# Reordering of the bias-table branch, the score/value pipeline and the grouped QKV projections across PE, ACT and DVE in the fused attention + FFN kernel

A Trainium2 kernel in raw Bass, reviewed for correctness before it was run.

## The reference

~~~python
import numpy as np
import jax
import jax.numpy as jnp
def _softmax(x, axis=-1):
    return jax.nn.softmax(x, axis=axis)
def _gelu(x):
    return jax.nn.gelu(x, approximate=True)
def _silu(x):
    return jax.nn.silu(x)
def _sigmoid(x):
    return jax.nn.sigmoid(x)
def _layernorm(x, axis=-1, eps=1e-05):
    m = jnp.mean(x, axis=axis, keepdims=True)
    v = jnp.var(x, axis=axis, keepdims=True)
    return (x - m) / jnp.sqrt(v + eps)
def _scatter_add(tgt, idx, src, axis=0):
    return tgt.at[idx].add(src)
def _segment_sum(src, seg, n):
    return jax.ops.segment_sum(src, seg, n)
kernel_name = 'mk_adaln_ffn_d1_seqx_r8_3cc887'
def setup_inputs(seed: int=0):
    np.random.seed(seed)
    _w = jnp.asarray
    def _rec_inputs():
        import jax
        import jax.numpy as jnp
        _rk = jax.random.key(seed)
        x = -0.0002928 + 1 * jax.random.normal(jax.random.fold_in(_rk, 1), (4, 256, 128), jnp.float32)
        _lenS = 256 - jax.random.randint(jax.random.fold_in(_rk, 7), (4,), 0, max(1, 256 // 4) + 1, jnp.int32)
        _lenS2 = 256 - jax.random.randint(jax.random.fold_in(_rk, 8), (4,), 0, max(1, 256 // 4) + 1, jnp.int32)
        cond_64 = -0.0184271 + 1.00439 * jax.random.normal(jax.random.fold_in(_rk, 12), (4, 64), jnp.float32)
        _validS = jnp.arange(256)[None, :] < _lenS[:, None]
        _validS2 = jnp.arange(256)[None, :] < _lenS2[:, None]
        _causal = jnp.tril(jnp.ones((256, 256), dtype=bool))
        mask_BxS_bf1 = jnp.ones((4, 256), dtype=bool)
        return (x, cond_64, mask_BxS_bf1)
    x, cond_64, mask_BxS_bf1 = _rec_inputs()
    def _L0_cond_setup():
        import jax, jax.numpy as jnp
        import numpy as np
        DIM = 128
        HEADS = 16
        DIM_HEAD = 64
        SCALE = 8.0
        def ln(x, g, eps=1e-05):
            mean = x.mean(axis=-1, keepdims=True)
            var = ((x - mean) ** 2).mean(axis=-1, keepdims=True)
            return (x - mean) * jax.lax.rsqrt(var + eps) * g
        def l2norm(t):
            n = jnp.maximum(jnp.linalg.norm(t, axis=-1, keepdims=True), 1e-12)
            return t / n
        def rel_pos_bias(n, w0, b0, g0, w1, b1, g1, w2, b2, dtype):
            pos = jnp.arange(-n + 1, n, dtype=dtype)[:, None]
            h = jax.nn.silu(ln(pos @ w0 + b0, g0))
            h = jax.nn.silu(ln(h @ w1 + b1, g1))
            h = h @ w2 + b2
            i = jnp.arange(n)
            idx = i[:, None] - i[None, :] + n - 1
            bias = h[idx]
            return jnp.transpose(bias, (2, 0, 1))
        key = jax.random.key(seed)
        ks = jax.random.split(key, 16)
        b, n = (2, 256)
        inner = HEADS * DIM_HEAD
        s = 0.02
        return {'x': jax.random.normal(ks[0], (b, n, DIM), jnp.float32), 'mask': jnp.ones((b, n), dtype=bool), 'g_norm': jnp.ones((DIM,), jnp.float32), 'Wq': jax.random.normal(ks[1], (DIM, inner), jnp.float32) * s, 'Wkv': jax.random.normal(ks[2], (DIM, 2 * DIM_HEAD), jnp.float32) * s, 'q_scale': jnp.ones((DIM_HEAD,), jnp.float32), 'k_scale': jnp.ones((DIM_HEAD,), jnp.float32), 'null_kv': jax.random.normal(ks[3], (2, DIM_HEAD), jnp.float32), 'null_attn_bias': jax.random.normal(ks[4], (HEADS,), jnp.float32), 'w0': jax.random.normal(ks[5], (1, DIM), jnp.float32) * s, 'b0': jnp.zeros((DIM,), jnp.float32), 'g0': jnp.ones((DIM,), jnp.float32), 'w1': jax.random.normal(ks[6], (DIM, DIM), jnp.float32) * s, 'b1': jnp.zeros((DIM,), jnp.float32), 'g1': jnp.ones((DIM,), jnp.float32), 'w2': jax.random.normal(ks[7], (DIM, HEADS), jnp.float32) * s, 'b2': jnp.zeros((HEADS,), jnp.float32), 'Wout': jax.random.normal(ks[8], (inner, DIM), jnp.float32) * s, 'g_out': jnp.ones((DIM,), jnp.float32)}
    _L0_cond_all = _L0_cond_setup()
    _L0_cond_in = {k: v for k, v in _L0_cond_all.items() if k in ('g_norm', 'Wq', 'Wkv', 'q_scale', 'k_scale', 'null_attn_bias', 'w0', 'b0', 'g0', 'w1', 'b1', 'g1', 'w2', 'b2', 'Wout', 'g_out')}
    del _L0_cond_all
    def _L0_ffn_setup():
        import jax, jax.numpy as jnp
        import numpy as np
        DIM = 128
        HEADS = 16
        HD = DIM // HEADS
        M = 32
        E = 4
        K = 2
        HID = 256
        MID = 256
        LB = 0.01
        EPS = 1.1920929e-07
        def _rms(x, w):
            return x * jax.lax.rsqrt(jnp.mean(x * x, axis=-1, keepdims=True) + EPS) * w
        def _gelu(x):
            return jax.nn.gelu(x, approximate=False)
        key = jax.random.key(seed)
        ks = jax.random.split(key, 20)
        d = DIM
        w = lambda k, s: jax.random.normal(k, s, jnp.float32) * 0.02
        return {'x': jax.random.normal(ks[0], (4, 128, d), jnp.float32), 'n1_w': jnp.ones((d,), jnp.float32), 'n2_w': jnp.ones((d,), jnp.float32), 'wq': w(ks[1], (d, d)), 'wk': w(ks[2], (d, d)), 'wv': w(ks[3], (d, d)), 'wo': w(ks[4], (d, d)), 'qn_w': jnp.ones((HD,), jnp.float32), 'kn_w': jnp.ones((HD,), jnp.float32), 'gate_w': w(ks[5], (E, d)), 'e0_up': w(ks[6], (HID, d)), 'e0_down': w(ks[7], (d, HID)), 'e1_w1': w(ks[8], (HID, d)), 'e1_w2': w(ks[9], (HID, d)), 'e1_down': w(ks[10], (d, HID)), 'e2_l1': w(ks[11], (MID, d)), 'e2_l2': w(ks[12], (HID, MID)), 'e2_l3': w(ks[13], (MID, HID)), 'e2_l4': w(ks[14], (d, MID)), 'e3_down': w(ks[15], (d, d)), 'e3_up': w(ks[16], (HID, d)), 'e3_out': w(ks[17], (d, HID))}
    _L0_ffn_all = _L0_ffn_setup()
    _L0_ffn_in = {k: v for k, v in _L0_ffn_all.items() if k in ('n1_w', 'n2_w', 'wq', 'wk', 'wv', 'wo', 'qn_w', 'kn_w', 'gate_w', 'e0_up', 'e0_down', 'e1_w1', 'e1_w2', 'e1_down', 'e2_l1', 'e2_l2', 'e2_l3', 'e2_l4', 'e3_down', 'e3_up', 'e3_out')}
    del _L0_ffn_all
    return {'x': x, 'cond_64': cond_64, 'mask_BxS_bf1': mask_BxS_bf1, 'L0_cond_g_norm': _L0_cond_in['g_norm'], 'L0_cond_Wq': _L0_cond_in['Wq'], 'L0_cond_Wkv': _L0_cond_in['Wkv'], 'L0_cond_q_scale': _L0_cond_in['q_scale'], 'L0_cond_k_scale': _L0_cond_in['k_scale'], 'L0_cond_null_attn_bias': _L0_cond_in['null_attn_bias'], 'L0_cond_w0': _L0_cond_in['w0'], 'L0_cond_b0': _L0_cond_in['b0'], 'L0_cond_g0': _L0_cond_in['g0'], 'L0_cond_w1': _L0_cond_in['w1'], 'L0_cond_b1': _L0_cond_in['b1'], 'L0_cond_g1': _L0_cond_in['g1'], 'L0_cond_w2': _L0_cond_in['w2'], 'L0_cond_b2': _L0_cond_in['b2'], 'L0_cond_Wout': _L0_cond_in['Wout'], 'L0_cond_g_out': _L0_cond_in['g_out'], 'L0_ffn_n1_w': _L0_ffn_in['n1_w'], 'L0_ffn_n2_w': _L0_ffn_in['n2_w'], 'L0_ffn_wq': _L0_ffn_in['wq'], 'L0_ffn_wk': _L0_ffn_in['wk'], 'L0_ffn_wv': _L0_ffn_in['wv'], 'L0_ffn_wo': _L0_ffn_in['wo'], 'L0_ffn_qn_w': _L0_ffn_in['qn_w'], 'L0_ffn_kn_w': _L0_ffn_in['kn_w'], 'L0_ffn_gate_w': _L0_ffn_in['gate_w'], 'L0_ffn_e0_up': _L0_ffn_in['e0_up'], 'L0_ffn_e0_down': _L0_ffn_in['e0_down'], 'L0_ffn_e1_w1': _L0_ffn_in['e1_w1'], 'L0_ffn_e1_w2': _L0_ffn_in['e1_w2'], 'L0_ffn_e1_down': _L0_ffn_in['e1_down'], 'L0_ffn_e2_l1': _L0_ffn_in['e2_l1'], 'L0_ffn_e2_l2': _L0_ffn_in['e2_l2'], 'L0_ffn_e2_l3': _L0_ffn_in['e2_l3'], 'L0_ffn_e2_l4': _L0_ffn_in['e2_l4'], 'L0_ffn_e3_down': _L0_ffn_in['e3_down'], 'L0_ffn_e3_up': _L0_ffn_in['e3_up'], 'L0_ffn_e3_out': _L0_ffn_in['e3_out']}
def reference(x, cond_64, mask_BxS_bf1, L0_cond_g_norm, L0_cond_Wq, L0_cond_Wkv, L0_cond_q_scale, L0_cond_k_scale, L0_cond_null_attn_bias, L0_cond_w0, L0_cond_b0, L0_cond_g0, L0_cond_w1, L0_cond_b1, L0_cond_g1, L0_cond_w2, L0_cond_b2, L0_cond_Wout, L0_cond_g_out, L0_ffn_n1_w, L0_ffn_n2_w, L0_ffn_wq, L0_ffn_wk, L0_ffn_wv, L0_ffn_wo, L0_ffn_qn_w, L0_ffn_kn_w, L0_ffn_gate_w, L0_ffn_e0_up, L0_ffn_e0_down, L0_ffn_e1_w1, L0_ffn_e1_w2, L0_ffn_e1_down, L0_ffn_e2_l1, L0_ffn_e2_l2, L0_ffn_e2_l3, L0_ffn_e2_l4, L0_ffn_e3_down, L0_ffn_e3_up, L0_ffn_e3_out):
    import jax
    import jax.numpy as jnp
    def _L0_cond_ref(x, mask, g_norm, Wq, Wkv, q_scale, k_scale, null_kv, null_attn_bias, w0, b0, g0, w1, b1, g1, w2, b2, Wout, g_out):
        import jax, jax.numpy as jnp
        import numpy as np
        DIM = 128
        HEADS = 16
        DIM_HEAD = 64
        SCALE = 8.0
        def ln(x, g, eps=1e-05):
            mean = x.mean(axis=-1, keepdims=True)
            var = ((x - mean) ** 2).mean(axis=-1, keepdims=True)
            return (x - mean) * jax.lax.rsqrt(var + eps) * g
        def l2norm(t):
            n = jnp.maximum(jnp.linalg.norm(t, axis=-1, keepdims=True), 1e-12)
            return t / n
        def rel_pos_bias(n, w0, b0, g0, w1, b1, g1, w2, b2, dtype):
            pos = jnp.arange(-n + 1, n, dtype=dtype)[:, None]
            h = jax.nn.silu(ln(pos @ w0 + b0, g0))
            h = jax.nn.silu(ln(h @ w1 + b1, g1))
            h = h @ w2 + b2
            i = jnp.arange(n)
            idx = i[:, None] - i[None, :] + n - 1
            bias = h[idx]
            return jnp.transpose(bias, (2, 0, 1))
        b, n, _ = x.shape
        xn = ln(x, g_norm)
        q = (xn @ Wq).reshape(b, n, HEADS, DIM_HEAD).transpose(0, 2, 1, 3)
        kv = xn @ Wkv
        k, v = (kv[..., :DIM_HEAD], kv[..., DIM_HEAD:])
        nk = jnp.broadcast_to(null_kv[0], (b, 1, DIM_HEAD))
        nv = jnp.broadcast_to(null_kv[1], (b, 1, DIM_HEAD))
        k = jnp.concatenate([nk, k], axis=1)
        v = jnp.concatenate([nv, v], axis=1)
        q = l2norm(q) * q_scale
        k = l2norm(k) * k_scale
        sim = jnp.einsum('bhid,bjd->bhij', q, k) * SCALE
        bias = rel_pos_bias(n, w0, b0, g0, w1, b1, g1, w2, b2, q.dtype)
        null_bias = jnp.broadcast_to(null_attn_bias[:, None, None], (HEADS, n, 1))
        attn_bias = jnp.concatenate([null_bias, bias], axis=-1)
        sim = sim + attn_bias
        neg = -jnp.finfo(sim.dtype).max
        causal = jnp.triu(jnp.ones((n, n + 1), dtype=bool), k=2)
        sim = jnp.where(causal, neg, sim)
        m = jnp.pad(mask, ((0, 0), (1, 0)), constant_values=True)[:, None, None, :]
        sim = jnp.where(m, sim, neg)
        attn = jax.nn.softmax(sim, axis=-1)
        out = jnp.einsum('bhij,bjd->bhid', attn, v)
        out = out.transpose(0, 2, 1, 3).reshape(b, n, HEADS * DIM_HEAD)
        return ln(out @ Wout, g_out)
    def _L0_ffn_ref(x, n1_w, n2_w, wq, wk, wv, wo, qn_w, kn_w, gate_w, e0_up, e0_down, e1_w1, e1_w2, e1_down, e2_l1, e2_l2, e2_l3, e2_l4, e3_down, e3_up, e3_out):
        import jax, jax.numpy as jnp
        import numpy as np
        DIM = 128
        HEADS = 16
        HD = DIM // HEADS
        M = 32
        E = 4
        K = 2
        HID = 256
        MID = 256
        LB = 0.01
        EPS = 1.1920929e-07
        def _rms(x, w):
            return x * jax.lax.rsqrt(jnp.mean(x * x, axis=-1, keepdims=True) + EPS) * w
        def _gelu(x):
            return jax.nn.gelu(x, approximate=False)
        B, T, C = x.shape
        h = _rms(x, n1_w)
        heads = lambda w_: (h @ w_.T).reshape(B, T, HEADS, HD).transpose(0, 2, 1, 3)
        q = _rms(heads(wq), qn_w)
        k = _rms(heads(wk), kn_w)
        v = heads(wv)
        scores = jnp.einsum('bhqd,bhkd->bhqk', q, k) * HD ** (-0.5)
        causal = jnp.tril(jnp.ones((T, T), bool))
        scores = jnp.where(causal[None, None], scores, -jnp.inf)
        attn = jax.nn.softmax(scores, axis=-1)
        ao = jnp.einsum('bhqk,bhkd->bhqd', attn, v).transpose(0, 2, 1, 3).reshape(B, T, C) @ wo.T
        ao = ao.at[:, :, :M].set(0.0)
        x = x + ao
        xf = _rms(x, n2_w).reshape(-1, C)
        N = xf.shape[0]
        logits = jnp.nan_to_num(xf @ gate_w.T)
        probs = jax.nn.softmax(logits, axis=-1)
        topv, topi = jax.lax.top_k(probs, K)
        topv = topv / (topv.sum(-1, keepdims=True) + 1e-08)
        wts = jnp.zeros((N, E), x.dtype).at[jnp.arange(N)[:, None], topi].add(topv)
        o0 = _gelu(xf @ e0_up.T) @ e0_down.T
        o1 = jax.nn.silu(xf @ e1_w1.T) * (xf @ e1_w2.T) @ e1_down.T
        o2 = _gelu(_gelu(_gelu(xf @ e2_l1.T) @ e2_l2.T) @ e2_l3.T) @ e2_l4.T
        o3 = _gelu(_gelu(xf @ e3_down.T) @ e3_up.T) @ e3_out.T
        moe = wts[:, 0:1] * o0 + wts[:, 1:2] * o1 + wts[:, 2:3] * o2 + wts[:, 3:4] * o3
        moe = moe.reshape(B, T, C).at[:, :, :M].set(0.0)
        return x + moe
    x = x + _L0_ffn_ref(_L0_cond_ref(x, mask_BxS_bf1, L0_cond_g_norm, L0_cond_Wq, L0_cond_Wkv, L0_cond_q_scale, L0_cond_k_scale, cond_64, L0_cond_null_attn_bias, L0_cond_w0, L0_cond_b0, L0_cond_g0, L0_cond_w1, L0_cond_b1, L0_cond_g1, L0_cond_w2, L0_cond_b2, L0_cond_Wout, L0_cond_g_out), L0_ffn_n1_w, L0_ffn_n2_w, L0_ffn_wq, L0_ffn_wk, L0_ffn_wv, L0_ffn_wo, L0_ffn_qn_w, L0_ffn_kn_w, L0_ffn_gate_w, L0_ffn_e0_up, L0_ffn_e0_down, L0_ffn_e1_w1, L0_ffn_e1_w2, L0_ffn_e1_down, L0_ffn_e2_l1, L0_ffn_e2_l2, L0_ffn_e2_l3, L0_ffn_e2_l4, L0_ffn_e3_down, L0_ffn_e3_up, L0_ffn_e3_out)
    return x
_drawn_inputs = setup_inputs
def setup_inputs(seed=0):
    import zlib
    import numpy as np
    out = dict(_drawn_inputs(seed))
    spreads = {'L0_cond_g_norm': (1.0, 0.2),
     'L0_cond_q_scale': (1.0, 0.2),
     'L0_cond_k_scale': (1.0, 0.2),
     'L0_cond_b0': (0.0, 0.588),
     'L0_cond_g0': (1.0, 0.6),
     'L0_cond_b1': (0.0, 0.389),
     'L0_cond_g1': (1.0, 0.6),
     'L0_cond_b2': (0.0, 0.497),
     'L0_cond_g_out': (1.0, 0.2),
     'L0_ffn_n1_w': (1.0, 0.6),
     'L0_ffn_n2_w': (1.0, 0.6),
     'L0_ffn_qn_w': (1.0, 0.6),
     'L0_ffn_kn_w': (1.0, 0.6)}
    factors = {'L0_ffn_wq': 8.0,
     'L0_ffn_wk': 8.0,
     'L0_ffn_wo': 2.735,
     'L0_ffn_gate_w': 8.0,
     'L0_ffn_e0_up': 8.0,
     'L0_ffn_e0_down': 8.0,
     'L0_ffn_e1_w1': 8.0,
     'L0_ffn_e1_w2': 8.0,
     'L0_ffn_e1_down': 8.0,
     'L0_ffn_e2_l1': 8.0,
     'L0_ffn_e2_l2': 8.0,
     'L0_ffn_e2_l3': 8.0,
     'L0_ffn_e2_l4': 8.0,
     'L0_ffn_e3_down': 8.0,
     'L0_ffn_e3_up': 8.0,
     'L0_ffn_e3_out': 8.0}
    for name, (base, spread) in spreads.items():
        noise = np.random.default_rng([zlib.crc32(name.encode()), seed]).standard_normal(out[name].shape)
        drawn = base * np.exp(spread * noise) if base else spread * noise
        out[name] = jnp.asarray(drawn.astype(out[name].dtype))
    for name, factor in factors.items():
        out[name] = (out[name] * factor).astype(out[name].dtype)
    return out
~~~

## The kernel before

This version passed the check below.

Parts that the change does not touch are left out, as marked.

~~~python
from contextlib import ExitStack
import concourse.bass as bass
from concourse import mybir
F32 = mybir.dt.float32
BF16 = mybir.dt.bfloat16
U8 = mybir.dt.uint8
ALU = mybir.AluOpType
ACT = mybir.ActivationFunctionType
AX = mybir.AxisListType
P = 128
B, S, D = 4, 256, 128
T = S // P
H, DH = 16, 64
M = H // 2
HD = D // H
HID = 256
E = 4
SLOT = (0, 1, 0, 0, 1, 0)
PART_STEPS = 8
GROUPS = ((0, 2 * T, 0), (2 * T, T, 3072), (3 * T, T, 3072))
OFF = 32
DN = D - OFF
KEYS = S + 1
GT = 3 * P
EPS = 1.1920929e-07
FAR = 1e30
ROOM = 60.0
C_GN, C_N1, C_N2, C_QS, C_KS, C_NK, C_QN, C_KN = range(8)
R_GO, R_W0, R_B0, R_G0, R_B1, R_G1 = (D * i for i in range(6))
R_QS, R_KS, R_NV = (6 * D + DH * i for i in range(3))
R_QN, R_KN = 6 * D + 3 * DH, 6 * D + 3 * DH + HD
R_ALL = R_KN + HD
A_KK, A_V, A_W1, A_W2 = 0, P, P + DH, 2 * P + DH
A_Q = A_W2 + H
A_O = A_Q + H * DH
A_ALL = A_O + M * D
W_QKV = 0
W_O = W_QKV + 3 * D
W_G = W_O + DN
# ... lines 40 to 47 left out
W_DN = W_U3 + HID
W_ALL = W_DN + E * 2 * DN
def adaln_ffn(nc, x_d, cols_d, rows_d, small_d, mask_d, wa_d, wb_d, out_d):
    with ExitStack() as ctx:
        def sb(name, shape, dt=F32):
            return ctx.enter_context(nc.sbuf_tensor(name, shape, dt))
        def ps(name, shape):
            return ctx.enter_context(nc.psum_tensor(name, shape, F32))
        def sem(name):
            return ctx.enter_context(nc.semaphore(name))
        table_d = nc.dram_tensor("bias_table", (H, GT), F32, kind="Internal").ap()
        qinv_d = nc.dram_tensor("q_inverse_norms", (B, P, S), F32, kind="Internal").ap()
        null_d = nc.dram_tensor("null_weights", (H, S), F32, kind="Internal").ap()
        zinv_d = nc.dram_tensor("softmax_inverse_sums", (B, P, S), F32, kind="Internal").ap()
# ... lines 62 to 210 left out
        def _(sp):
# ... lines 212 to 214 left out
            sp.dma_start(small[:], small_d).then_inc(s["ld_small"], 16)
            sp.dma_start(wa[:], wa_d).then_inc(s["ld_wa"], 16)
            sp.dma_start(mask_u8[:], mask_d).then_inc(s["ld_mask"], 16)
            sp.dma_start(wb[:], wb_d).then_inc(s["ld_wb"], 16)
# ... lines 219 to 227 left out
            spread_queries(0)
            sp.wait_ge(s["table_ready"], 1)
            sp.dma_start(table_d, table[:]).then_inc(s["table_stored"], 16)
            sp.wait_ge(s["null_ready"], 1)
            sp.dma_start(null_d, null_row[:]).then_inc(s["table_stored"], 16)
            sp.wait_ge(s["table_stored"], 32)
            for e in range(2):
# ... lines 235 to 261 left out
        def _(pool):
# ... lines 263 to 300 left out
            def operands(b):
                pool.wait_ge(s["keo_done"], 2 * (b + 1))
                pool.wait_ge(s["vn_done"], T)
                pool.wait_ge(s["mask_ready"], 1)
                pool.wait_ge(s["qk_chunk"], 6 * b)
# ... lines 306 to 336 left out
            group_rstd(1)
            pool.wait_ge(s["v2_done"], 1)
            values2_in_place(0)
            normalised(B - 1)
            group_rstd(2)
            pool.wait_ge(s["v2_done"], 3)
            with pool.Fori(1, B) as b:
                values2_in_place(b)
            for h in range(2):
                rstd(sum_sq[:], rms_eps, ve_rms[:], rs_rms[:], s["f_stat"], s["f_rstd"], s["f_var"], h)
                pool.wait_ge(s["x3_done"], 2 * (h + 1))
                pool.tensor_tensor(quarter(x, h), quarter(x, h), quarter(x2, h), ALU.add).then_inc(s["xs_ready"], 1)
        @block.scalar
        def _(act):
            nc_ = nc.scalar
            def bias_tanh(layer):
                act.wait_ge(s["bias_tanh_in"], layer + 1)
                nc_.activation(ht, hb, ACT.Tanh, scale=0.5).then_inc(s["bias_tanh"], 1)
            def norms(b):
                def queries(g):
                    act.wait_ge(s["q_proj"], 2 * b + g + 1)
                    nc_.activation(qsq[:, 4 * g:4 * g + 4], halves(sc[:, 1024 * g:1024 * (g + 1)], 4), ACT.Square).then_inc(s["qsq_ready"], 1)
                    nc_.copy(qt[:, b, 4 * g:4 * g + 4], halves(sc[:, 1024 * g:1024 * (g + 1)], 4)).then_inc(s["q_raw"], 1)
                nc_.preload_act_table(ACT.Sqrt)
                queries(0)
                act.wait_ge(s["k_proj"], b + 1)
                nc_.activation(ksq[:, 0:P - 1], oa[:, 0:P - 1], ACT.Square)
                nc_.activation(ksq[:, P:KEYS], oa[:, P:KEYS], ACT.Square).then_inc(s["ksq_ready"], 1)
                act.wait_ge(s["keo_done"], 2 * b)
                nc_.copy(kr[:, 0:P - 1], oa[:, 0:P - 1])
                nc_.copy(kr[:, P:KEYS], oa[:, P:KEYS]).then_inc(s["kr_ready"], 1)
                queries(1)
                act.wait_ge(s["kmax_ready"], b + 1)
                nc_.activation(ksr[:], kmx[:], ACT.Sqrt).then_inc(s["ksqrt_ready"], 1)
                act.wait_ge(s["qmax_ready"], b + 1)
                nc_.activation(qsr[:], qmx[:], ACT.Sqrt).then_inc(s["qsqrt_ready"], 1)
            bias_tanh(0)
            act.wait_ge(s["ld_cols"], 16)
            nc_.copy(kr[:, P - 1:P], cols[:, C_NK:C_NK + 1])
            nc_.activation(ksq[:, P - 1:P], cols[:, C_NK:C_NK + 1], ACT.Square)
            bias_tanh(1)
            norms(0)
            act.wait_ge(s["bias_top"], 1)
            nc_.activation(table[:, P - 1:P - 1 + S], mb[0:H, S:2 * S], ACT.Exp, bias=top[:, 3:4]).then_inc(s["table_ready"], 1)
            nc_.activation(null_row[:], zeros[0:H, :], ACT.Exp, bias=top[:, 0:1]).then_inc(s["null_ready"], 1)
            with act.Fori(1, B) as b:
                norms(b)
            act.wait_ge(s["shifts"], 1)
            nc_.preload_act_table(ACT.Exp)
            def group_read(i):
                first, n, at = GROUPS[i]
                act.wait_ge(s["qkv_done"], i + 1)
                group = halves(banks[:, at:at + 512 * n], n)
                nc_.copy(qk_raw[:, 0:n], group[:, :, 0:2 * D]).then_inc(s["raw_ready"], 1)
                nc_.copy(v2[:, first // T:(first + n) // T].rearrange("p b t h d -> p (b t) (h d)"), group[:, :, 2 * D:3 * D]).then_inc(s["v2_done"], 1)
                act.wait_ge(s["raw_ready"], i + 1)
                nc_.activation(sq2[:, 0:n], qk_raw[:, 0:n], ACT.Square).then_inc(s["sq2_ready"], 1)
            def group_roots(i):
                n = GROUPS[i][1]
                act.wait_ge(s["s64_ready"], i + 1)
                nc_.activation(r64[:, 0:n], v64[:, 0:n], ACT.Sqrt).then_inc(s["r64_ready"], 1)
                nc_.preload_act_table(ACT.Exp)
            def exps(b, last=False):
                def chunk(c):
                    act.wait_ge(s["qk_chunk"], 6 * b + c + 1)
                    if not (isinstance(b, int) and b == 0):
                        act.wait_ge(s["z_done"], 2 * b - 1 + c // 3)
                    nc_.activation(pb[c], sc[:, 1024 * (c % 2):1024 * (c % 2 + 1)], ACT.Exp,
                                   bias=shift1[:, 3:4]).then_inc(s["exp_done"], 1)
                def evacuate(g):
                    act.wait_ge(s["pv_done"], 2 * b + g + 1)
                    act.wait_ge(s["on_ready"], b)
                    nc_.copy(o_raw[:, 4 * g:4 * g + 4], halves(oa, 4)).then_inc(s["o_evac"], 1)
                chunk(0)
                chunk(1)
                act.wait_ge(s["qk_x"], b + 1)
                nc_.activation(px[0:2], mb[0:2, 0:32].rearrange("p (e m q) -> p e m q", e=2, m=M), ACT.Exp,
                               bias=shift1[0:2, 3:4]).then_inc(s["px_exp"], 1)
                chunk(2)
                chunk(3)
                evacuate(0)
                if last:
                    group_read(0)
                chunk(4)
                chunk(5)
                if last:
                    group_roots(0)
                evacuate(1)
            exps(0)
            with act.Fori(1, B - 1) as b:
                exps(b)
            exps(B - 1, True)
            def chunk2(b, c):
                act.wait_ge(s["qk2_chunk"], 6 * b + c + 1)
                if not (isinstance(b, int) and b == 0):
                    act.wait_ge(s["pv2_done"], 2 * b - 1 + c // 3)
                nc_.activation(pb[c], sc[:, 1024 * SLOT[c]:1024 * (SLOT[c] + 1)], ACT.Exp, bias=shift2[:, 3:4]).then_inc(s["exp2_done"], 1)
            def evacuate2(b, g):
                act.wait_ge(s["pv2_done"], 2 * b + g + 1)
                act.wait_ge(s["o2_turned"], b)
                nc_.copy(o2s[:, g], oa[:, 512 * g:512 * (g + 1)]).then_inc(s["o2_evac"], 1)
            def turned(b):
                act.wait_ge(s["ao_turned"], b + 1)
                nc_.copy(aoT[:], tm[:, 0:S]).then_inc(s["aoT_ready"], 1)
            def second_group(b, group=None):
                chunk2(b, 3)
                if group:
                    group_read(group)
                    group_roots(group)
                chunk2(b, 4)
                evacuate2(b, 0)
                chunk2(b, 5)
                evacuate2(b, 1)
            for c in range(3):
                chunk2(0, c)
            second_group(0, 1)
            group_read(2)
            group_roots(2)
            with act.Fori(1, B) as b:
                for c in range(3):
                    chunk2(b, c)
                turned(b - 1)
                second_group(b)
            def unit(b, n, out, func=ACT.Gelu, scale=1.0, width=512):
                act.wait_ge(s["u_done"], 8 * b + n + 1)
                src = sc[:, 512 * (n % 4):512 * (n % 4) + width]
                nc_.activation(out, src if width < 512 else halves(src, 2), func, scale=scale).then_inc(s["u_act"], 1)
            def first_units(b):
                unit(b, 0, h2a)
                unit(b, 1, h3a, width=S)
                act.wait_ge(s["down_done"], 2 * b)
                unit(b, 2, h0)
                unit(b, 3, h2b)
            def last_units(b):
                unit(b, 4, th1, ACT.Tanh, 0.5)
                unit(b, 6, h3b)
                unit(b, 7, h2c)
            nc_.preload_act_table(ACT.Gelu)
            first_units(0)
            turned(B - 1)
            last_units(0)
            act.wait_ge(s["gates"], 7)
            nc_.activation(ga[2][:], lg[:], ACT.Exp).then_inc(s["gate_exp"], 1)
            nc_.preload_act_table(ACT.Gelu)
            with act.Fori(1, B) as b:
# ... lines 482 to 484 left out
        def _(dve):
# ... lines 486 to 504 left out
            def bias_norm(layer, gain):
# ... lines 506 to 509 left out
                v.tensor_tensor(hb, hb, row(gain)[:, None, :].to_broadcast([P, T, D]), ALU.mult).then_inc(s["bias_tanh_in"], 1)
            def bias_silu(layer):
                dve.wait_ge(s["bias_tanh"], layer + 1)
                v.scalar_tensor_tensor(hb, ht, 1.0, hb, ALU.add, ALU.mult).then_inc(s["bias_turn_in"], 1)
            def bias_transposed(layer):
                dve.wait_ge(s["bias_turned"], layer + 1)
                v.tensor_scalar(hT[:], mb[:, 0:S], 0.5, None, ALU.mult).then_inc(s["bias_hT"], 1)
            def transposed(h):
                dve.wait_ge(s["xt_done"], h + 1)
# ... lines 519 to 525 left out
            def values(h):
                dve.wait_ge(s["v_proj"], h + 1)
                for i in range(T):
                    b, at = T * h + i, 512 * h + 3 * DH * i
                    v.tensor_tensor(vn[:, b, 0:2], halves(oa[:, at:at + 2 * DH], 2), mask[:, b, 0:2, None].to_broadcast([P, 2, DH]), ALU.mult)
                    last = v.tensor_tensor(vn[0:2, b, 2:3], oa[0:2, None, at + 2 * DH:at + 3 * DH], mask[0:2, b, 2:3, None].to_broadcast([2, 1, DH]),
                                           ALU.mult)
                last.then_inc(s["vn_done"], 1)
            dve.wait_ge(s["ld_rows"], 16)
            dve.wait_ge(s["pos_ready"], 1)
# ... lines 536 to 549 left out
            for t in range(B * T):
                v.tensor_scalar(xc[:, t], x[:, t], mv_x[:, t, 0:1], rs_x[:, t:t + 1], ALU.subtract, ALU.mult).then_inc(s["xc_ready"], 1)
            bias_silu(0)
            dve.wait_ge(s["ld_cols"], 16)
            dve.wait_ge(s["zeroed"], 1)
# ... lines 555 to 557 left out
            dve.wait_ge(s["bias_mm1"], 1)
            step(v.tensor_tensor(hb, halves(zb[:, 0:S], T), row(R_B1)[:, None, :].to_broadcast([P, T, D]), ALU.add))
            bias_stats()
            dve.wait_ge(s["ld_mask"], 16)
            v.tensor_copy(mask[:], mask_u8[:]).then_inc(s["mask_ready"], 1)
            dve.wait_ge(s["mask_ready"], 1)
            values(0)
            bias_norm(1, R_G1)
            values(1)
            for sh, (rq, rk, width), bound in ((shift1, (R_QS, R_KS, DH), 8.0), (shift2, (R_QN, R_KN, HD), HD ** 0.5)):
                for i, r in enumerate((rq, rk)):
                    last = v.tensor_reduce(sh[:, i:i + 1], row(r, width), AX.X, ALU.max, apply_absolute_value=True)
                step(last)
                step(v.tensor_tensor(sh[:, 2:3], sh[:, 0:1], sh[:, 1:2], ALU.mult))
                v.tensor_scalar(sh[:, 3:4], sh[:, 2:3], -bound, ROOM, ALU.mult, ALU.add)
            v.scalar_tensor_tensor(gain2[:], row(R_QN, HD), HD ** -0.5, row(R_KN, HD), ALU.mult, ALU.mult)
            step(v.scalar_tensor_tensor(qk_scale[:], cols[:, C_QS:C_QS + 1], 8.0, cols[:, C_KS:C_KS + 1], ALU.mult, ALU.mult))
            v.memset(zmx[:], 1.0).then_inc(s["shifts"], 1)
            def inverses(b):
                dve.wait_ge(s["kss_done"], b + 1)
                v.tensor_scalar(kmx[:], oa[:, 512:512 + KEYS], 1e-24, None, ALU.max).then_inc(s["kmax_ready"], 1)
# ... lines 579 to 581 left out
                v.reciprocal(kin[:], ksr[:]).then_inc(s["kin_ready"], 1)
                dve.wait_ge(s["consts"], 1)
                dve.wait_ge(s["qsqrt_ready"], b + 1)
                v.reciprocal(qin[:, b], qsr[:]).then_inc(s["qinv_ready"], 1)
                dve.wait_ge(s["kr_ready"], b + 1)
                dve.wait_ge(s["kin_ready"], b + 1)
                for e in range(2):
                    r = slice(DH * e, DH * (e + 1))
                    v.scalar_tensor_tensor(keo[r, b, e], kr[r, :], qk_scale[r, 0:1], kin[r, :], ALU.mult, ALU.mult).then_inc(s["keo_done"], 1)
            inverses(0)
            bias_silu(1)
            bias_transposed(1)
            dve.wait_ge(s["ld_small"], 16)
            dve.wait_ge(s["bias_mm2"], 1)
            v.tensor_reduce(top[:, 0:1], mb[0:H, S:2 * S], AX.X, ALU.max)
            step(v.tensor_tensor(top[:, 1:2], small[:, 1:2], small[:, 0:1], ALU.subtract))
            step(v.tensor_tensor(top[:, 2:3], top[:, 0:1], top[:, 1:2], ALU.max))
            v.tensor_scalar(top[:, 3:4], top[:, 2:3], -1.0, None, ALU.mult)
            v.tensor_tensor(top[:, 0:1], top[:, 1:2], top[:, 2:3], ALU.subtract).then_inc(s["bias_top"], 1)
            with dve.Fori(1, B) as b:
                inverses(b)
            dve.wait_ge(s["bias_loaded"], 16 * 10)
            n_sq = [0]
            def square_sums(first, n, stat):
                part = x2[:, first:first + n]
                v.tensor_tensor(sq_x[:, 0:n], part, part, ALU.mult).then_inc(s["sq_x_ready"], 1)
                n_sq[0] += 1
                dve.wait_ge(s["sq_x_ready"], n_sq[0])
                v.tensor_reduce(sum_sq[:, 0:n, None], sq_x[:, 0:n], AX.X, ALU.add).then_inc(stat, 1)
            def over_rms(first, n, ready):
                v.tensor_tensor(xc[:, first:first + n], x2[:, first:first + n], rs_rms[:, 0:n, None].to_broadcast([P, n, D]),
                                ALU.mult).then_inc(ready, 1)
            def group_sums(i):
                first, n, _ = GROUPS[i]
                dve.wait_ge(s["x2_done"], (first + n) // T)
                square_sums(first, n, s["r_stat"])
            def group_scaled(i):
                first, n, _ = GROUPS[i]
                dve.wait_ge(s["r_rstd"], i + 1)
                over_rms(first, n, s["h2_ready"])
            def group_gain(i):
                n = GROUPS[i][1]
                dve.wait_ge(s["h2_turned"], i + 1)
                v.tensor_scalar(hT2[:, 0:D * n], (zb if i else mb)[:, 0:D * n], cols[:, C_N1:C_N1 + 1], D ** 0.5, ALU.mult, ALU.mult).then_inc(s["hT2_ready"], 1)
            def group_head_sums(i):
                n = GROUPS[i][1]
                dve.wait_ge(s["sq2_ready"], i + 1)
                v.tensor_reduce(s64[:, 0:n], sq2[:, 0:n].rearrange("p t (h d) -> p t h d", d=HD), AX.X, ALU.add).then_inc(s["p3_dve"], 1)
                dve.wait_ge(s["p3_dve"], 2 * i + 1)
                v.tensor_scalar(v64[:, 0:n], s64[:, 0:n], 1.0 / HD, EPS, ALU.mult, ALU.add).then_inc(s["s64_ready"], 1)
            def group_normalised(i):
# ... lines 633 to 636 left out
                for w in range(2):
                    last = v.tensor_tensor(qkn[:, w, first:first + n].rearrange("p t (h d) -> p t h d", d=HD),
                                           qk_raw[:, 0:n, D * w:D * (w + 1)].rearrange("p t (h d) -> p t h d", d=HD),
                                           i64[:, 0:n, H * w:H * (w + 1), None].to_broadcast([P, n, H, HD]), ALU.mult)
                last.then_inc(s["qkn_ready"], 1)
                dve.wait_ge(s["qkn_ready"], i + 1)
            def weigh(b, tail, last=False):
                def chunk(c):
                    g, k = divmod(c, 3)
                    dve.wait_ge(s["exp_done"], 6 * b + c + 1)
                    if k < 2:
                        p, w = pb[c].rearrange("p (e m i) -> p e m i", e=2, m=2), eb0[:, :, 4 * g + 2 * k:4 * g + 2 * k + 2]
                    else:
                        p, w = pb[c].rearrange("p (e m i) -> p e m i", e=2, m=4), eb1[:, :, 4 * g:4 * g + 4]
                    v.tensor_tensor(p, p, w, ALU.mult).then_inc(s["mult_done"], 1)
                chunk(0)
                chunk(1)
                dve.wait_ge(s["px_exp"], b + 1)
                v.tensor_tensor(px[0:2], px[0:2], ebx[:], ALU.mult).then_inc(s["px_ready"], 1)
                if last:
                    group_sums(0)
                chunk(2)
                if last:
                    group_scaled(0)
                chunk(3)
                if last:
                    group_gain(0)
                    group_head_sums(0)
                chunk(4)
                chunk(5)
                if tail:
                    norm_y(b - 1)
                if last:
                    group_normalised(0)
                    split(0)
                dve.wait_ge(s["z_done"], 2 * b + 2)
                v.tensor_scalar(zmx[:], zb[:, 0:S], 1e-37, None, ALU.max).then_inc(s["zmax_done"], 1)
                dve.wait_ge(s["zmax_done"], b + 1)
                dve.wait_ge(s["zinv_stored"], 16 * b)
                v.reciprocal(zin[:], zmx[:]).then_inc(s["zinv_ready"], 1)
            def norm_y(b):
                dve.wait_ge(s["y_done"], b + 1)
                for t in range(T):
                    last = v.bn_stats(st[:, t], mb[:, S + D * t:S + D * (t + 1)])
                last.then_inc(s["y_parts"], 1)
                dve.wait_ge(s["consts"], 1)
# ... lines 683 to 687 left out
                for t in range(T):
                    last = v.tensor_scalar(yn[:, t], mb[:, S + D * t:S + D * (t + 1)], mv[:, t, 0:1], rs[:, t:t + 1], ALU.subtract, ALU.mult)
                last.then_inc(s["y_norm"], 1)
                dve.wait_ge(s["y_norm"], b + 1)
# ... lines 692 to 726 left out
            weigh(B - 1, True, True)
            def operands_out(b, g):
                dve.wait_ge(s["parts_turned"], 2 * b + g + 1)
                v.tensor_copy(qT2[:, 4 * g:4 * g + 4], halves(turned_bf[:, 0:1024], 4))
# ... lines 731 to 745 left out
            dve.wait_ge(s["operands_zeroed"], 1)
            operands_out(0, 0)
            operands_out(0, 1)
            group_sums(1)
            group_scaled(1)
            split(1)
            group_gain(1)
            operands_out(1, 0)
            group_head_sums(1)
            group_normalised(1)
            operands_out(1, 1)
            norm_y(B - 1)
            group_sums(2)
            group_scaled(2)
            group_gain(2)
            group_head_sums(2)
            group_normalised(2)
            with dve.Fori(1, B - 1) as b:
                split(b + 1)
                weighted_outputs(b - 1)
                operands_out(b + 1, 0)
                add_attention(b - 1)
                operands_out(b + 1, 1)
            weighted_outputs(B - 2)
            add_attention(B - 2)
# ... lines 771 to 796 left out
            NT = B * T
# ... lines 798 to 840 left out
        def _(pe):
            mm, turn = nc.tensor.matmul, nc.tensor.transpose
            def bias_turn(layer):
                pe.wait_ge(s["bias_turn_in"], layer + 1)
                for t in range(T):
# ... lines 846 to 858 left out
            for h in range(2):
# ... lines 860 to 862 left out
                last.then_inc(s["xt_done"], 1)
            bias_turn(0)
            pe.wait_ge(s["ld_wa"], 16)
            pe.wait_ge(s["ld_rows"], 16)
            values_of(0)
            pe.wait_ge(s["bias_hT"], 1)
            for t in range(T):
                last = mm(zb[:, D * t:D * (t + 1)], hT[:, P * t:P * (t + 1)], wa[:, A_W1:A_W1 + D], start=True, stop=True)
            last.then_inc(s["bias_mm1"], 1)
            values_of(1)
            def project(b):
                def queries(g):
                    if not (isinstance(b, int) and b == 0):
                        pe.wait_ge(s["q_raw"], 2 * b - 1 + g)
                    for m in range(4 * g, 4 * g + 4):
                        last = mm(sc[:, S * m:S * (m + 1)], wa[:, A_Q + P * m:A_Q + P * (m + 1)], xb[:, b], start=True, stop=True)
                    last.then_inc(s["q_proj"], 1)
                def query_sums(g):
                    pe.wait_ge(s["qsq_ready"], 2 * b + g + 1)
                    for r in range(4):
                        last = mm(zb[32 * r:32 * (r + 1), 0:S], pair_rows[:, g], qsq[:, 4 * g + r], start=(g == 0), stop=(g == 1))
                    last.then_inc(s["qss_done"], 1)
                queries(0)
                pe.wait_ge(s["kr_ready"], b)
                mm(oa[:, 0:KEYS], wa[:, A_KK:A_KK + P], xk[:, b], start=True, stop=True).then_inc(s["k_proj"], 1)
                queries(1)
                pe.wait_ge(s["ksq_ready"], b + 1)
                pe.wait_ge(s["kmax_ready"], b)
                mm(oa[:, 512:512 + KEYS], half_ones[:], ksq[:], start=True, stop=True).then_inc(s["kss_done"], 1)
                pe.wait_ge(s["qmax_ready"], b)
                query_sums(0)
                query_sums(1)
            pe.wait_ge(s["vn_done"], T)
            project(0)
            bias_turn(1)
            pe.wait_ge(s["bias_hT"], 2)
            mm(mb[0:H, S:2 * S], wa[:, A_W2:A_W2 + H], hT[:], start=True, stop=True).then_inc(s["bias_mm2"], 1)
            with pe.Fori(1, B) as b:
                project(b)
            def scores(b, c):
                g, k = divmod(c, 3)
                if not (isinstance(b, int) and 6 * b + c < 2):
                    pe.wait_ge(s["exp_done"], 6 * b + c - 1)
                for e in range(2):
                    if k < 2:
                        m0 = 4 * g + 2 * k
                        lhs, rhs = kf[:, e, 0:P], qt[:, b, m0:m0 + 2]
                    else:
                        lhs, rhs = kf[:, e, P:2 * P], qt[:, b, 4 * g:4 * g + 4, P:S]
                    out = sc[:, 1024 * (c % 2) + 512 * e:1024 * (c % 2) + 512 * (e + 1)]
                    last = mm(out.rearrange("p (m i) -> p m i", m=rhs.shape[1]), lhs, rhs, start=True, stop=True)
                last.then_inc(s["qk_chunk"], 1)
            def extra_scores(b):
                if not (isinstance(b, int) and b < 2):
                    pe.wait_ge(s["y_norm"], b - 1)
                for e in range(2):
                    last = mm(mb[0:2, 16 * e:16 * (e + 1)].rearrange("p (m q) -> p m q", q=2), kf[:, e, S - 1:KEYS],
                              qt[:, b, :, P - 1:S:P], start=True, stop=True)
                last.then_inc(s["qk_x"], 1)
            def values(b, g):
# ... lines 923 to 927 left out
                for k in range(2):
                    for part in range(3):
                        for e in range(2):
# ... lines 931 to 936 left out
                            else:
                                out, rhs = by_pair[:, :, P - 1:S:P], px[:, e, 4 * g + 2 * k:4 * g + 2 * k + 2]
                            last = mm(out, vf[:, part], rhs, start=(part == 0), stop=(part == 2))
                last.then_inc(s["pv_done"], 1)
            def sums(b, g):
# ... lines 942 to 944 left out
                for e in range(2):
                    for part in range(3):
                        for r in range(4):
# ... lines 948 to 950 left out
                            elif part == 1:
                                out, rhs = out[:, P:S], late[:, e, r]
                            else:
                                out, rhs = out[:, P - 1:S:P], px[:, e, 4 * g + r]
                            last = mm(out, ocm[:, part, 2 * g + e], rhs, start=(g == 0 and e == 0 and part == 0),
                                      stop=(g == 1 and e == 1 and part == 2), skip_group_check=True)
                last.then_inc(s["z_done"], 1)
            def out_product(b):
                pe.wait_ge(s["on_ready"], b + 1)
                for t in range(T):
                    for m in range(M):
                        last = mm(mb[:, S + D * t:S + D * (t + 1)], on[:, m, P * t:P * (t + 1)],
                                  wa[:, A_O + D * m:A_O + D * (m + 1)], start=(m == 0), stop=(m == M - 1))
                last.then_inc(s["y_done"], 1)
            def project2(i):
                first, n, at = GROUPS[i]
                pe.wait_ge(s["h2_ready"], i + 1)
                for t in range(n):
                    last = turn((zb if i else mb)[:, D * t:D * (t + 1)], xc[:, first + t], ident[:])
                last.then_inc(s["h2_turned"], 1)
                pe.wait_ge(s["hT2_ready"], i + 1)
                for t in range(n):
                    last = mm(banks[:, at + 512 * t:at + 512 * t + 3 * D], hT2[:, P * t:P * (t + 1)], wb[:, W_QKV:W_QKV + 3 * D], start=True, stop=True)
                last.then_inc(s["qkv_done"], 1)
            def attend(b, tail, last=False):
                pe.wait_ge(s["q_done"], b + 1)
                pe.wait_ge(s["kf_ready"], b + 1)
                scores(b, 0)
                scores(b, 1)
                extra_scores(b)
                scores(b, 2)
                scores(b, 3)
                values(b, 0)
                sums(b, 0)
                if last:
                    pe.wait_ge(s["ld_wb"], 16)
                    pe.wait_ge(s["px_exp"], b + 1)
                    pe.wait_ge(s["exp_done"], 6 * b + 4)
                    project2(0)
                    pe.wait_ge(s["v2_done"], 1)
                scores(b, 4)
                scores(b, 5)
                if tail:
                    out_product(b - 1)
                values(b, 1)
                sums(b, 1)
            pe.wait_ge(s["q_raw"], 2 * B)
            attend(0, False)
            with pe.Fori(1, B - 1) as b:
                attend(b, True)
            attend(B - 1, True, True)
            def turn_parts(b, g):
                pe.wait_ge(s["parts_ready"], b + 1)
                if not (isinstance(b, int) and b == 0):
                    pe.wait_ge(s["exp2_done"], 6 * b - 4 + 3 * g)
                elif g:
                    pe.wait_ge(s["operands2_ready"], 1)
                for w in range(2):
                    by_token = parts[:, w].rearrange("p (t h) s d -> p t (h s d)", t=T)
                    for m in range(4):
                        for t in range(T):
                            at = 1024 * w + S * m + P * t
                            last = turn(turned_bf[:, at:at + P], by_token[:, t, P * (4 * g + m):P * (4 * g + m + 1)], ident_bf[:])
                last.then_inc(s["parts_turned"], 1)
            def scores2(b, c, following=True):
                g, k = divmod(c, 3)
                start = isinstance(b, int) and b == 0
                if c == 0:
                    pe.wait_ge(s["operands2_ready"], 2 * b + 1)
# ... lines 1020 to 1042 left out
            def values2(b, g):
# ... lines 1044 to 1048 left out
                for k in range(2):
                    for part in range(2):
                        for r in range(4):
# ... lines 1052 to 1054 left out
                            else:
                                out, rhs = out[:, P:S], pb[3 * g + 2][:, P * (4 * k + r):P * (4 * k + r + 1)]
                            last = mm(out, v2f[:, part, 8 * g + 4 * k + r], rhs, start=(k == 0 and part == 0), stop=(part == 1),
                                      skip_group_check=True)
                last.then_inc(s["pv2_done"], 1)
            def turn_outputs(b):
                pe.wait_ge(s["o2_evac"], 2 * (b + 1))
                if not (isinstance(b, int) and b == 0):
                    pe.wait_ge(s["x3_done"], b)
                for t in range(T):
# ... lines 1065 to 1072 left out
            def out_product2(b):
                pe.wait_ge(s["aoT_ready"], b + 1)
                for t in range(T):
                    last = mm(tm[:, 512 + DN * t:512 + DN * (t + 1)], aoT[:, P * t:P * (t + 1)], wb[:, W_O:W_O + DN], start=True, stop=True)
                last.then_inc(s["wo_done"], 1)
            def attend2(b, tail, following):
                scores2(b, 0)
                scores2(b, 1)
                if tail:
                    turn_outputs(b - 1)
                scores2(b, 2)
                if following:
                    turn_parts(b + 1, 0)
                if tail:
                    turn_back(b - 1)
                scores2(b, 3)
                if not tail:
                    project2(1)
                values2(b, 0)
                scores2(b, 4, following)
                if tail:
                    out_product2(b - 1)
                scores2(b, 5)
                if following:
                    turn_parts(b + 1, 1)
                values2(b, 1)
            pe.wait_ge(s["exp_done"], 6 * B)
            turn_parts(0, 0)
            turn_parts(0, 1)
            attend2(0, False, True)
            pe.wait_ge(s["v2_done"], 2)
            out_product(B - 1)
            project2(2)
            pe.wait_ge(s["v2_done"], 3)
            with pe.Fori(1, B - 1) as b:
                attend2(b, True, True)
            attend2(B - 1, True, False)
            def gate(h, turned, logits):
                pe.wait_ge(s["f_ready"], h + 1)
                for t in range(4):
                    last = turn(turned[:, D * t:D * (t + 1)], xc[:, 4 * h + t], ident[:])
                last.then_inc(s["f_turned"], 1)
                pe.wait_ge(s["xfT_ready"], h + 1)
                for t in range(4):
                    last = mm(logits[:, E * t:E * (t + 1)], xfT[:, 2 * h + t // 2, P * (t % 2):P * (t % 2 + 1)], wb[:, W_G:W_G + E],
                              start=True, stop=True)
                last.then_inc(s["gate_done"], 1)
            def layer(n, w, src, outs=2):
                chunks = len(src)
                for o in range(outs):
                    for i, part in enumerate(src):
                        last = mm(sc[:, 512 * (n % 4) + S * o:512 * (n % 4) + S * (o + 1)],
                                  wb[:, w + HID * i + P * o:w + HID * i + P * (o + 1)], part, start=(i == 0), stop=(i == chunks - 1))
                last.then_inc(s["u_done"], 1)
# ... lines 1127 to 1172 left out
def kernel(**a):
# ... lines 1174 to 1182 left out
    cols = np.stack([c["g_norm"], f["n1_w"], f["n2_w"], np.tile(c["q_scale"], 2), np.tile(c["k_scale"], 2),
                     np.tile(cond[0], 2), np.tile(f["qn_w"], H), np.tile(f["kn_w"], H)], axis=1)
# ... lines 1185 to 1203 left out
    ins = [nc.dram_tensor(k, v.shape, mybir.dt.from_np(v.dtype), kind="ExternalInput").ap() for k, v in arrays.items()]
    out = nc.dram_tensor("out", (B * S, D), F32, kind="ExternalOutput").ap()
# ... lines 1206 to 1209 left out
~~~

## The change

The change hides latency by moving work between existing waits. The relative-position bias MLP now finishes during the first key/query projection instead of after it, so the table reaches DRAM sooner. In the first attention, chunk 4 is scored and exponentiated before group 0's outputs are evacuated. `project2` is split into `turn2` (transposes) and `project2` (QKV matmuls), so the transposes issue early. The last cond output product moves inside the first trip of the second attention, with `norm_y(B - 1)` moved up on DVE to match.

~~~diff
--- before.py
+++ after.py
@@ -351,8 +351,12 @@
             nc_ = nc.scalar
             def bias_tanh(layer):
                 act.wait_ge(s["bias_tanh_in"], layer + 1)
                 nc_.activation(ht, hb, ACT.Tanh, scale=0.5).then_inc(s["bias_tanh"], 1)
+            def bias_table():
+                act.wait_ge(s["bias_top"], 1)
+                nc_.activation(table[:, P - 1:P - 1 + S], mb[0:H, S:2 * S], ACT.Exp, bias=top[:, 3:4]).then_inc(s["table_ready"], 1)
+                nc_.activation(null_row[:], zeros[0:H, :], ACT.Exp, bias=top[:, 0:1]).then_inc(s["null_ready"], 1)
             def norms(b):
                 def queries(g):
                     act.wait_ge(s["q_proj"], 2 * b + g + 1)
                     nc_.activation(qsq[:, 4 * g:4 * g + 4], halves(sc[:, 1024 * g:1024 * (g + 1)], 4), ACT.Square).then_inc(s["qsq_ready"], 1)
@@ -365,8 +369,11 @@
                 act.wait_ge(s["keo_done"], 2 * b)
                 nc_.copy(kr[:, 0:P - 1], oa[:, 0:P - 1])
                 nc_.copy(kr[:, P:KEYS], oa[:, P:KEYS]).then_inc(s["kr_ready"], 1)
                 queries(1)
+                if isinstance(b, int):
+                    bias_table()
+                    nc_.preload_act_table(ACT.Sqrt)
                 act.wait_ge(s["kmax_ready"], b + 1)
                 nc_.activation(ksr[:], kmx[:], ACT.Sqrt).then_inc(s["ksqrt_ready"], 1)
                 act.wait_ge(s["qmax_ready"], b + 1)
                 nc_.activation(qsr[:], qmx[:], ACT.Sqrt).then_inc(s["qsqrt_ready"], 1)
@@ -375,11 +382,8 @@
             nc_.copy(kr[:, P - 1:P], cols[:, C_NK:C_NK + 1])
             nc_.activation(ksq[:, P - 1:P], cols[:, C_NK:C_NK + 1], ACT.Square)
             bias_tanh(1)
             norms(0)
-            act.wait_ge(s["bias_top"], 1)
-            nc_.activation(table[:, P - 1:P - 1 + S], mb[0:H, S:2 * S], ACT.Exp, bias=top[:, 3:4]).then_inc(s["table_ready"], 1)
-            nc_.activation(null_row[:], zeros[0:H, :], ACT.Exp, bias=top[:, 0:1]).then_inc(s["null_ready"], 1)
             with act.Fori(1, B) as b:
                 norms(b)
             act.wait_ge(s["shifts"], 1)
             nc_.preload_act_table(ACT.Exp)
@@ -413,14 +417,13 @@
                 nc_.activation(px[0:2], mb[0:2, 0:32].rearrange("p (e m q) -> p e m q", e=2, m=M), ACT.Exp,
                                bias=shift1[0:2, 3:4]).then_inc(s["px_exp"], 1)
                 chunk(2)
                 chunk(3)
+                chunk(4)
                 evacuate(0)
+                chunk(5)
                 if last:
                     group_read(0)
-                chunk(4)
-                chunk(5)
-                if last:
                     group_roots(0)
                 evacuate(1)
             exps(0)
             with act.Fori(1, B - 1) as b:
@@ -441,13 +444,14 @@
             def second_group(b, group=None):
                 chunk2(b, 3)
                 if group:
                     group_read(group)
-                    group_roots(group)
                 chunk2(b, 4)
                 evacuate2(b, 0)
                 chunk2(b, 5)
                 evacuate2(b, 1)
+                if group:
+                    group_roots(group)
             for c in range(3):
                 chunk2(0, c)
             second_group(0, 1)
             group_read(2)
@@ -563,8 +567,9 @@
             dve.wait_ge(s["mask_ready"], 1)
             values(0)
             bias_norm(1, R_G1)
             values(1)
+            bias_silu(1)
             for sh, (rq, rk, width), bound in ((shift1, (R_QS, R_KS, DH), 8.0), (shift2, (R_QN, R_KN, HD), HD ** 0.5)):
                 for i, r in enumerate((rq, rk)):
                     last = v.tensor_reduce(sh[:, i:i + 1], row(r, width), AX.X, ALU.max, apply_absolute_value=True)
                 step(last)
@@ -587,19 +592,17 @@
                 dve.wait_ge(s["kin_ready"], b + 1)
                 for e in range(2):
                     r = slice(DH * e, DH * (e + 1))
                     v.scalar_tensor_tensor(keo[r, b, e], kr[r, :], qk_scale[r, 0:1], kin[r, :], ALU.mult, ALU.mult).then_inc(s["keo_done"], 1)
-            inverses(0)
-            bias_silu(1)
             bias_transposed(1)
             dve.wait_ge(s["ld_small"], 16)
             dve.wait_ge(s["bias_mm2"], 1)
             v.tensor_reduce(top[:, 0:1], mb[0:H, S:2 * S], AX.X, ALU.max)
             step(v.tensor_tensor(top[:, 1:2], small[:, 1:2], small[:, 0:1], ALU.subtract))
             step(v.tensor_tensor(top[:, 2:3], top[:, 0:1], top[:, 1:2], ALU.max))
             v.tensor_scalar(top[:, 3:4], top[:, 2:3], -1.0, None, ALU.mult)
             v.tensor_tensor(top[:, 0:1], top[:, 1:2], top[:, 2:3], ALU.subtract).then_inc(s["bias_top"], 1)
-            with dve.Fori(1, B) as b:
+            with dve.Fori(0, B) as b:
                 inverses(b)
             dve.wait_ge(s["bias_loaded"], 16 * 10)
             n_sq = [0]
             def square_sums(first, n, stat):
@@ -658,13 +661,14 @@
                 chunk(2)
                 if last:
                     group_scaled(0)
                 chunk(3)
+                chunk(4)
                 if last:
                     group_gain(0)
+                chunk(5)
+                if last:
                     group_head_sums(0)
-                chunk(4)
-                chunk(5)
                 if tail:
                     norm_y(b - 1)
                 if last:
                     group_normalised(0)
@@ -751,11 +755,11 @@
             split(1)
             group_gain(1)
             operands_out(1, 0)
             group_head_sums(1)
+            norm_y(B - 1)
+            operands_out(1, 1)
             group_normalised(1)
-            operands_out(1, 1)
-            norm_y(B - 1)
             group_sums(2)
             group_scaled(2)
             group_gain(2)
             group_head_sums(2)
@@ -882,8 +886,12 @@
                     for r in range(4):
                         last = mm(zb[32 * r:32 * (r + 1), 0:S], pair_rows[:, g], qsq[:, 4 * g + r], start=(g == 0), stop=(g == 1))
                     last.then_inc(s["qss_done"], 1)
                 queries(0)
+                if isinstance(b, int):
+                    pe.wait_ge(s["bias_hT"], 2)
+                    mm(mb[0:H, S:2 * S], wa[:, A_W2:A_W2 + H], hT[:], start=True, stop=True).then_inc(s["bias_mm2"], 1)
+                    pe.wait_ge(s["vn_done"], T)
                 pe.wait_ge(s["kr_ready"], b)
                 mm(oa[:, 0:KEYS], wa[:, A_KK:A_KK + P], xk[:, b], start=True, stop=True).then_inc(s["k_proj"], 1)
                 queries(1)
                 pe.wait_ge(s["ksq_ready"], b + 1)
@@ -891,13 +899,10 @@
                 mm(oa[:, 512:512 + KEYS], half_ones[:], ksq[:], start=True, stop=True).then_inc(s["kss_done"], 1)
                 pe.wait_ge(s["qmax_ready"], b)
                 query_sums(0)
                 query_sums(1)
-            pe.wait_ge(s["vn_done"], T)
+            bias_turn(1)
             project(0)
-            bias_turn(1)
-            pe.wait_ge(s["bias_hT"], 2)
-            mm(mb[0:H, S:2 * S], wa[:, A_W2:A_W2 + H], hT[:], start=True, stop=True).then_inc(s["bias_mm2"], 1)
             with pe.Fori(1, B) as b:
                 project(b)
             def scores(b, c):
                 g, k = divmod(c, 3)
@@ -961,14 +966,16 @@
                     for m in range(M):
                         last = mm(mb[:, S + D * t:S + D * (t + 1)], on[:, m, P * t:P * (t + 1)],
                                   wa[:, A_O + D * m:A_O + D * (m + 1)], start=(m == 0), stop=(m == M - 1))
                 last.then_inc(s["y_done"], 1)
-            def project2(i):
-                first, n, at = GROUPS[i]
+            def turn2(i):
+                first, n, _ = GROUPS[i]
                 pe.wait_ge(s["h2_ready"], i + 1)
                 for t in range(n):
                     last = turn((zb if i else mb)[:, D * t:D * (t + 1)], xc[:, first + t], ident[:])
                 last.then_inc(s["h2_turned"], 1)
+            def project2(i):
+                _, n, at = GROUPS[i]
                 pe.wait_ge(s["hT2_ready"], i + 1)
                 for t in range(n):
                     last = mm(banks[:, at + 512 * t:at + 512 * t + 3 * D], hT2[:, P * t:P * (t + 1)], wb[:, W_QKV:W_QKV + 3 * D], start=True, stop=True)
                 last.then_inc(s["qkv_done"], 1)
@@ -979,18 +986,19 @@
                 scores(b, 1)
                 extra_scores(b)
                 scores(b, 2)
                 scores(b, 3)
+                scores(b, 4)
+                if last:
+                    pe.wait_ge(s["px_exp"], b + 1)
+                    turn2(0)
                 values(b, 0)
+                scores(b, 5)
                 sums(b, 0)
                 if last:
                     pe.wait_ge(s["ld_wb"], 16)
-                    pe.wait_ge(s["px_exp"], b + 1)
-                    pe.wait_ge(s["exp_done"], 6 * b + 4)
+                    pe.wait_ge(s["exp_done"], 6 * b + 6)
                     project2(0)
-                    pe.wait_ge(s["v2_done"], 1)
-                scores(b, 4)
-                scores(b, 5)
                 if tail:
                     out_product(b - 1)
                 values(b, 1)
                 sums(b, 1)
@@ -1080,8 +1088,10 @@
                 scores2(b, 1)
                 if tail:
                     turn_outputs(b - 1)
                 scores2(b, 2)
+                if not tail:
+                    turn2(1)
                 if following:
                     turn_parts(b + 1, 0)
                 if tail:
                     turn_back(b - 1)
@@ -1091,18 +1101,20 @@
                 values2(b, 0)
                 scores2(b, 4, following)
                 if tail:
                     out_product2(b - 1)
+                else:
+                    pe.wait_ge(s["v2_done"], 2)
+                    out_product(B - 1)
                 scores2(b, 5)
                 if following:
                     turn_parts(b + 1, 1)
                 values2(b, 1)
-            pe.wait_ge(s["exp_done"], 6 * B)
+            pe.wait_ge(s["v2_done"], 1)
             turn_parts(0, 0)
             turn_parts(0, 1)
             attend2(0, False, True)
-            pe.wait_ge(s["v2_done"], 2)
-            out_product(B - 1)
+            turn2(2)
             project2(2)
             pe.wait_ge(s["v2_done"], 3)
             with pe.Fori(1, B - 1) as b:
                 attend2(b, True, True)
~~~

## The check

The check is the build for the chip, then a run in the instruction-level simulator with its race detector on. The run must end, and the outputs must be finite and agree with the reference within bounds. The ways it can end:

A. it passes
B. a data race: two accesses to the same memory (SBUF, PSUM or DRAM) that nothing orders, a PSUM bank conflict among them
C. a semaphore race: a wait that different increments can meet, or an increment or clear that is not ordered with a wait and can change what the wait sees
D. deadlock or hang: instructions wait on each other for ever, whether the build finds the cycle, the simulator stops, or the run times out
E. NaN or inf turns up in an output or on the way
F. wrong values: finite, but they differ from the reference by more than the check allows
G. a read of memory that was never written or still holds another tile's data, or an access out of bounds
H. the build refuses the kernel: no space, an operand or instruction that the hardware rules do not allow, or a check of the builder such as low-precision accumulation
I. the chip stops the program with an error

## The review, before the run

Lines hidden from view include Pool's body, the buffer declarations and some waits. PSUM placement is inferred from use: `sc` is banks 0-3, `oa` is 4-5, and `mb`/`zb` are 6-7.

**Bias branch.**
- PE now runs `bias_turn(1)` before `project(0)`. It needs `bias_turn_in` 2 from `bias_silu(1)`, which DVE now issues right after `values(1)`. That needs only ACT's `bias_tanh(1)`, so there is no cycle.
- `queries(0)` writes `sc` before the `vn_done` wait. The `bias_turn_in` wait already places it after DVE's `transposed` and `values`.
- `pe.wait_ge(s["vn_done"], T)` still precedes the first new write of `oa`.
- `bias_mm2` writes `mb[0:H, S:2 * S]` after `bias_hT` 2, so DVE has finished reading that bank. ACT reads it after `bias_top`. PE does not write `mb` again before `q_raw` reaches 2B.
- ACT blocks on `bias_top` before `kmax_ready`. DVE produces `bias_top` before its first `inverses`, so no cycle arises.
- `Fori(0, B)` covers the same four trips. The waits `b + 1` and `2 * b` keep their values.

**First attention, ordinary trip.**
- `scores(b, 4)` waits `exp_done` 6b+3 (chunk 2) and `scores(b, 5)` waits 6b+4 (chunk 3). Each is the last reader of its `sc` half.
- ACT's chunk 4 comes before `evacuate(0)` and chunk 5 after it. Of the mults, PE's `values(b, 0)` needs only 6b+3, so both engines advance.
- The `pb` reuse wait `2 * b - 1 + c // 3` is unchanged.

**Last trip (b = 3).**
- `turn2(0)` fills all 512 columns of `mb`. The `px_exp` 4 wait covers ACT's read. `extra_scores(3)` waited `y_norm` 2, so y(1) has been consumed.
- y(2) is written by `out_product` only after `project2(0)` waits `hT2_ready` 1, so `group_gain(0)` has read `mb`.
- `project2(0)` overwrites columns in all four banks of `sc` after `exp_done` 24, which means all six chunks are read.
- `turn_parts(0, 0)` then waits `v2_done` 1, after both ACT copies. The dropped `exp_done` 6B wait is implied.
- The chain is `turn2(0)` ← `h2_ready` 1 ← `group_scaled(0)` ← chunk 2 and Pool's `r_rstd` 1. It would deadlock only if Pool had to see `values(3, 0)` before `group_rstd(0)`. Nothing visible suggests that, and `normalised(B - 1)` comes later.
- The accumulation in `zb` across `sums` 0 and 1 stays intact. The work between them goes to `sc`, `mb` and `oa`.

**Second attention, trip 0.**
- `turn2(1)` writes `zb` after `h2_ready` 2, which follows DVE's `zmx` read.
- `project2(1)` uses banks 6-7 after `hT2_ready` 2. `out_product(B - 1)` reuses `mb` after `v2_done` 2.
- DVE's `norm_y(B - 1)` needs that product. PE reaches it after `scores2(0, 4)`, and the `operands_out(1, 0)` it may depend on is already earlier on DVE.
- `operands_out(1, 1)` needs `turn_parts(1, 1)`, which needs `exp2_done` 5.
- `group_normalised(1)` needs ACT's roots, now after `evacuate2(0, 1)`, hence after `values2(0, 1)`. PE issues that before blocking in `turn2(2)`. No cycle exists.
- `group_read(2)` overwrites `qk_raw` after `qkv_done` 3, which follows `group_gain(2)` and therefore `group_normalised(1)`.
- `project2(2)` overwrites `mb` after `norm_y(B - 1)`. `hT2` reuse is ordered through `h2_turned`.
- The visible `p3_dve` increments and waits keep their order.

**Numerics and tables.** No arithmetic changed. Sqrt is preloaded again after the table's Exp, and Exp after each `group_roots`. As the Trainium skill's "ScalarE: Activation LUTs" says, a function missing from the active set gives wrong values without a fault, but this is normally prevented, since a load is put before every activation that needs one, so this order matters for time. It holds.

**Least trusted place.** `bias_table` reads `zeros` and writes `table`, and no ACT wait shown names their initialisation. `bias_top` used to follow `inverses(0)`, which contains `dve.wait_ge(s["consts"], 1)`; now it precedes it. `zeroed` is still waited earlier on DVE. The repeated `consts` wait inside `norm_y` suggests that it does not carry this dependency. If `zeros` or `table` belongs to `consts` and nothing earlier orders it, this is a race.

Chances: A 0.73, B 0.11, C 0.02, D 0.07, E 0.01, F 0.02, G 0.02, H 0.01, I 0.01.
Forecast: A.

## The result

The version passed the check.

## Which parts matter

Each of these was run through the same check:

- the change without its part at lines 355 to 381 (from `def norms(b):`) of the kernel before: passed the check

## Why

The full change passed, and it also passed without its ACT part (lines 355 to 381, the `bias_table()` move). That move is therefore separable from the rest. No other part was left out in a run; the slips below are read from the code and not run.

**Bias branch, three engines.**
- PE now has `bias_turn(1)` before `project(0)`, so it waits for `bias_turn_in` 2. DVE posts that in `bias_silu(1)`, now right after `values(1)`.
- A slip: leave `bias_silu(1)` after `inverses(0)`. DVE would wait there for `kss_done` 1, which PE posts in `project(0)`, behind `bias_turn(1)`, which waits for DVE. That is a cycle.
- With the ACT move, ACT waits for `bias_top` before it posts `qsqrt_ready`. DVE posts `bias_top` before `with dve.Fori(0, B) as b:`, so the wait on `qsqrt_ready` comes later. Had `inverses(0)` stayed ahead of `bias_top`, the two engines would wait for each other.
- Without the ACT move, ACT takes `bias_top` after `norms(0)`. DVE has posted it before it enters `inverses`, so that order is acyclic too, as the run shows.

**Last trip of the first attention, b = 3.**
- `turn2(0)` fills `mb` from column 0 to 511. `pe.wait_ge(s["px_exp"], b + 1)` covers ACT's read of the extra scores. `extra_scores(3)` had waited for `y_norm` 2, so y(1) was consumed.
- `project2(0)` overwrites `sc`. Six chunks over four trips make 24, which is `6 * b + 6`. The old `6 * b + 4` = 22 would no longer do, because chunk 5 is now scored before it and could still be unread. Chunk 4 has been read by then, since `project2(0)` waits for `group_gain(0)`, which DVE issues after its `chunk(4)`.
- `out_product(2)` writes `mb` after `project2(0)` has waited for `hT2_ready` 1, so `group_gain(0)` has read the transposes.
- `pe.wait_ge(s["v2_done"], 1)` holds `turn_parts(0, 0)` until ACT has read `sc`. It replaces the wait for 24, which `project2(0)` already made.

**First trip of the second attention.**
- `project2(1)` writes from column 3072, the `mb` and `zb` banks by the review's inference. `out_product(B - 1)` then reuses `mb` columns 256 to 511. `pe.wait_ge(s["v2_done"], 2)` comes between them; without it no visible wait would keep PE from writing while `group_read(1)` reads.
- On DVE, `norm_y(B - 1)` stands after `group_gain(1)`. On PE, `project2(1)` stands before `out_product(B - 1)`. If `norm_y(B - 1)` were moved above `group_gain(1)`, DVE would wait for `y_done` 4 while PE waits in `project2(1)` for `hT2_ready` 2, which DVE posts later.
- `group_roots(1)` now follows `evacuate2(0, 1)`, which needs `values2(0, 1)`. PE issues that before it waits in `turn2(2)`.
- `turn2(2)` reuses `zb` after the same `v2_done` 2. `project2(2)` reuses both banks after `hT2_ready` 3, which DVE posts after `norm_y(B - 1)`.

**Tables.** `nc_.preload_act_table(ACT.Sqrt)` follows `bias_table()`. `group_roots` ends by preloading Exp, before any later exponential.

**Not settled.** The visible lines do not show what orders ACT's read of `zeros` and write of `table` after their initialisation. The pass means the race detector found nothing there; it does not name the line. How much time any part saves is not shown.

## On a chip

No run on a chip is shown. The Trainium skill's "PSUM — Partial Sum Buffer" says that two engines on one bank and quadrant at once raise an error and can spoil data, so the `mb` and `zb` handovers, now under other timing, rest on the semaphore waits in the code and on a simulator pass.

## The review in hindsight

The forecast was right. What decided it was tracing each moved wait to its producer in engine order. The review placed `bias_silu(1)` right after `values(1)`, and put `bias_top` before DVE's first `inverses`. It counted 24 exponentials before `project2(0)`, and found `v2_done` 2 between `project2(1)` and `out_product(B - 1)`. Those are places where a small slip could have closed a cycle or opened a race.

The place it trusted least, `zeros` and `table` in `bias_table`, was a fair doubt, since DVE now posts `bias_top`, which releases the read, ahead of `inverses(0)` and its `consts` wait. The result closes it as far as the detector sees.

One step was weak: "The repeated `consts` wait inside `norm_y` suggests that it does not carry this dependency". A repeated wait says nothing about which buffers the semaphore guards. The review kept the doubt conditional, so the step did no harm.

It gave the deadlock argument for `norm_y(B - 1)` briefly. It named the product's place on PE and the `operands_out(1, 0)` before it on DVE, but not that `group_gain(1)` must also come first, because `project2(1)` waits for it before the product is issued.

## What to carry to other kernels

When work moves earlier on one engine, list for each moved wait what its producer must pass first on its own engine; here PE's `bias_turn(1)` could move ahead of `project(0)` only with DVE's `bias_silu(1)` moved ahead of `inverses(0)`. When a block that overwrites a bank moves past further readers, recount its wait, as 22 became 24 here. After moving activations, follow the active table too: by the Trainium skill's "ScalarE: Activation LUTs" a load is normally put before every activation that needs one, and every switch to a different set costs time.
